# Moving PSUM evacuation to VectorE with an in-place residual, and moving the low-half split and the bias add to GpSimd

A Trainium2 kernel in raw Bass, reviewed for correctness before it was run.

## The reference

~~~python
import numpy as np
import jax
import jax.numpy as jnp
def _softmax(x, axis=-1):
    return jax.nn.softmax(x, axis=axis)
def _gelu(x):
    return jax.nn.gelu(x, approximate=True)
def _silu(x):
    return jax.nn.silu(x)
def _sigmoid(x):
    return jax.nn.sigmoid(x)
def _layernorm(x, axis=-1, eps=1e-5):
    m = jnp.mean(x, axis=axis, keepdims=True)
    v = jnp.var(x, axis=axis, keepdims=True)
    return (x - m) / jnp.sqrt(v + eps)
def _scatter_add(tgt, idx, src, axis=0):
    return tgt.at[idx].add(src)
def _segment_sum(src, seg, n):
    return jax.ops.segment_sum(src, seg, n)
kernel_name = 'mk_conv_preact_d1_conv_nchw512_e32413'
def setup_inputs(seed: int = 0):
    np.random.seed(seed)
    _w = jnp.asarray
    def _rec_inputs():
        import jax
        import jax.numpy as jnp
        _gk = jax.random.key(seed)
        x = -8.268e-05 + 0.9999 * jax.random.normal(jax.random.fold_in(_gk, 1), (32, 512, 56, 56), jnp.float32)
        return x
    x = _rec_inputs()
    def _L0_conv_setup():
        import jax, jax.numpy as jnp
        import numpy as np
        EPS = 1e-05
        B, CIN, COUT, H, W = (32, 512, 512, 56, 56)
        K = 4
        A = 32
        key = jax.random.key(seed)
        ks = jax.random.split(key, 16)
        s = lambda fan: 1.0 / np.sqrt(fan)
        return {'x': jax.random.normal(ks[0], (B, CIN, H, W), jnp.float32), 'fc_w': jax.random.normal(ks[1], (A, CIN), jnp.float32) * s(CIN), 'abn_g': jnp.ones((A,), jnp.float32), 'abn_b': jnp.zeros((A,), jnp.float32), 'abn_m': jax.random.normal(ks[2], (A,), jnp.float32) * 0.1, 'abn_v': jax.random.uniform(ks[3], (A,), jnp.float32, 0.5, 1.5), 'ch_w': jax.random.normal(ks[4], (CIN, A), jnp.float32) * s(A), 'ch_b': jnp.zeros((CIN,), jnp.float32), 'fl_w': jax.random.normal(ks[5], (COUT, A), jnp.float32) * s(A), 'fl_b': jnp.zeros((COUT,), jnp.float32), 'kn_w': jax.random.normal(ks[6], (K, A), jnp.float32) * s(A), 'kn_b': jnp.zeros((K,), jnp.float32), 'weight': jax.random.normal(ks[7], (K, COUT, CIN), jnp.float32) * s(CIN), 'bn_g': jnp.ones((COUT,), jnp.float32), 'bn_b': jnp.zeros((COUT,), jnp.float32), 'bn_m': jax.random.normal(ks[8], (COUT,), jnp.float32) * 0.1, 'bn_v': jax.random.uniform(ks[9], (COUT,), jnp.float32, 0.5, 1.5)}
    _L0_conv_all = _L0_conv_setup()
    _L0_conv_in = {k: v for k, v in _L0_conv_all.items() if k in ('fc_w', 'abn_g', 'abn_b', 'abn_m', 'abn_v', 'ch_w', 'ch_b', 'fl_w', 'fl_b', 'kn_w', 'kn_b', 'weight', 'bn_g', 'bn_b', 'bn_m', 'bn_v', )}
    del _L0_conv_all
    return {
        "x": x,
        "L0_conv_fc_w": _L0_conv_in["fc_w"],
        "L0_conv_abn_g": _L0_conv_in["abn_g"],
        "L0_conv_abn_b": _L0_conv_in["abn_b"],
        "L0_conv_abn_m": _L0_conv_in["abn_m"],
        "L0_conv_abn_v": _L0_conv_in["abn_v"],
        "L0_conv_ch_w": _L0_conv_in["ch_w"],
        "L0_conv_ch_b": _L0_conv_in["ch_b"],
        "L0_conv_fl_w": _L0_conv_in["fl_w"],
        "L0_conv_fl_b": _L0_conv_in["fl_b"],
        "L0_conv_kn_w": _L0_conv_in["kn_w"],
        "L0_conv_kn_b": _L0_conv_in["kn_b"],
        "L0_conv_weight": _L0_conv_in["weight"],
        "L0_conv_bn_g": _L0_conv_in["bn_g"],
        "L0_conv_bn_b": _L0_conv_in["bn_b"],
        "L0_conv_bn_m": _L0_conv_in["bn_m"],
        "L0_conv_bn_v": _L0_conv_in["bn_v"],
    }
def reference(x, L0_conv_fc_w, L0_conv_abn_g, L0_conv_abn_b, L0_conv_abn_m, L0_conv_abn_v, L0_conv_ch_w, L0_conv_ch_b, L0_conv_fl_w, L0_conv_fl_b, L0_conv_kn_w, L0_conv_kn_b, L0_conv_weight, L0_conv_bn_g, L0_conv_bn_b, L0_conv_bn_m, L0_conv_bn_v):
    import jax
    import jax.numpy as jnp
    def _L0_conv_ref(x, fc_w, abn_g, abn_b, abn_m, abn_v, ch_w, ch_b, fl_w, fl_b, kn_w, kn_b, weight, bn_g, bn_b, bn_m, bn_v):
        import jax, jax.numpy as jnp
        import numpy as np
        EPS = 1e-05
        B, CIN, COUT, H, W = (32, 512, 512, 56, 56)
        K = 4
        A = 32
        pooled = jnp.mean(x, axis=(2, 3))
        h = pooled @ fc_w.T
        h = (h - abn_m) * (abn_g / jnp.sqrt(abn_v + EPS)) + abn_b
        h = jax.nn.relu(h)
        ch_att = jax.nn.sigmoid(h @ ch_w.T + ch_b)
        fl_att = jax.nn.sigmoid(h @ fl_w.T + fl_b)
        kn_att = jax.nn.softmax(h @ kn_w.T + kn_b, axis=1)
        agg_w = jnp.einsum('bk,koc->boc', kn_att, weight)
        xm = x * ch_att[:, :, None, None]
        y = jnp.einsum('bchw,boc->bohw', xm, agg_w)
        y = y * fl_att[:, :, None, None]
        inv = bn_g / jnp.sqrt(bn_v + EPS)
        y = (y - bn_m[None, :, None, None]) * inv[None, :, None, None] + bn_b[None, :, None, None]
        return y
    def _gn(v, G=32, eps=1e-5):
        B_, C_, H_, W_ = v.shape
        g = v.reshape(B_, G, C_ // G, H_, W_)
        m = jnp.mean(g, axis=(2, 3, 4), keepdims=True)
        s = jnp.var(g, axis=(2, 3, 4), keepdims=True)
        return ((g - m) / jnp.sqrt(s + eps)).reshape(v.shape)
    def _ln_c(v, eps=1e-6):
        m = jnp.mean(v, axis=1, keepdims=True)
        s = jnp.var(v, axis=1, keepdims=True)
        return (v - m) / jnp.sqrt(s + eps)
    def _ln_t(v, eps=1e-5):
        m = jnp.mean(v, axis=-1, keepdims=True)
        s = jnp.var(v, axis=-1, keepdims=True)
        return (v - m) / jnp.sqrt(s + eps)
    def _to_tokens(v):
        B_, C_, H_, W_ = v.shape
        return v.reshape(B_, C_, H_ * W_).transpose(0, 2, 1)
    def _from_tokens(t, like):
        B_, C_, H_, W_ = like.shape
        return t.transpose(0, 2, 1).reshape(B_, C_, H_, W_)
    x = x + _L0_conv_ref(_gn(x), L0_conv_fc_w, L0_conv_abn_g, L0_conv_abn_b, L0_conv_abn_m, L0_conv_abn_v, L0_conv_ch_w, L0_conv_ch_b, L0_conv_fl_w, L0_conv_fl_b, L0_conv_kn_w, L0_conv_kn_b, L0_conv_weight, L0_conv_bn_g, L0_conv_bn_b, L0_conv_bn_m, L0_conv_bn_v)
    return x
_drawn_inputs = setup_inputs
def setup_inputs(seed=0):
    import zlib
    import numpy as np
    out = dict(_drawn_inputs(seed))
    spreads = {'L0_conv_abn_g': (1.0, 0.6),
     'L0_conv_abn_b': (0.0, 0.8),
     'L0_conv_ch_b': (0.0, 0.8),
     'L0_conv_fl_b': (0.0, 0.8),
     'L0_conv_kn_b': (0.0, 0.566),
     'L0_conv_bn_g': (1.0, 0.2),
     'L0_conv_bn_b': (0.0, 0.1)}
    factors = {'L0_conv_fc_w': 8.0,
     'L0_conv_abn_m': 3.408,
     'L0_conv_abn_v': 8.0,
     'L0_conv_ch_w': 8.0,
     'L0_conv_fl_w': 8.0,
     'L0_conv_kn_w': 4.593}
    for name, (base, spread) in spreads.items():
        noise = np.random.default_rng([zlib.crc32(name.encode()), seed]).standard_normal(out[name].shape)
        drawn = base * np.exp(spread * noise) if base else spread * noise
        out[name] = jnp.asarray(drawn.astype(out[name].dtype))
    for name, factor in factors.items():
        out[name] = (out[name] * factor).astype(out[name].dtype)
    return out
~~~

## The kernel before

This version passed the check below.

~~~python
import concourse.bass as bass
from concourse import mybir
from contextlib import ExitStack
P = 128
GROUP = 16
HIDDEN = 32
KERNELS = 4
CHUNKS = 7
RING = 2 * CHUNKS
BANKS = 7
X_SCALE = 256.0
W_TOP = 2.0 ** 15
GN_EPS = 1e-5
BN_EPS = 1e-5
def columns(ct):
    sizes = [("fc", ct * HIDDEN), ("heads", (2 * ct + KERNELS) * HIDDEN), ("head_bias", 2 * ct + KERNELS),
             ("bn_v", ct), ("abn_v", HIDDEN), ("abn_g", HIDDEN), ("abn_b", HIDDEN), ("abn_m", HIDDEN),
             ("bn_g", ct), ("bn_b", ct), ("bn_m", ct), ("group", P), ("ident", P)]
    at, where = 0, {}
    for name, n in sizes:
        where[name] = (at, at + n)
        at += n
    return where, at
class Turn:
    def __init__(self, engine, i):
        self.engine, self.i, self.known = engine, i, {}
    def at(self, per_turn, c):
        if isinstance(self.i, int):
            return self.i * per_turn + c
        if per_turn not in self.known:
            self.known[per_turn] = self.engine.snap(self.i * per_turn)
        return self.known[per_turn] + c
def build(nc, x, wt, par, out):
    f32, f16 = mybir.dt.float32, mybir.dt.float16
    ALU, ACT, AX = mybir.AluOpType, mybir.ActivationFunctionType, mybir.AxisListType
    B, C, HW = x.shape
    CT = C // P
    COLS = HW // CHUNKS
    TURNS = B // 2
    HEADS = 2 * CT + KERNELS
    where, n_par = columns(CT)
    x_d = x.rearrange("b (t p) n -> b p t n", p=P)
    out_d = out.rearrange("b (t p) n -> b p t n", p=P)
    ctx = ExitStack()
    with ctx:
        def sb(name, shape, dt=f32):
            return ctx.enter_context(nc.sbuf_tensor(name, shape, dt))
        def sem(name):
            return ctx.enter_context(nc.semaphore(name))
        xs = sb("x_ring", [P, RING, CT, COLS])
        xn = sb("x_norm", [P, 2, CT, COLS])
        xhi = sb("x_hi", [P, 2, CT, COLS], f16)
        xlo = sb("x_lo", [P, 2, CT, COLS], f16)
        y = sb("y", [P, 2, CT, COLS])
        w = sb("weight", [P, KERNELS, CT, C])
        mix = sb("mixed_weight", [P, CT, C])
        whi = sb("w_hi", [P, 2, CT, C], f16)
        wlo = sb("w_lo", [P, 2, CT, C], f16)
        pa = sb("params", [P, n_par])
        ones = sb("ones", [P, P])
        bst = sb("chunk_stats", [P, 2, CT, CHUNKS, 6])
        mv = sb("mean_var", [P, CT, 2])
        gm = sb("group_mean", [P, CT])
        dev = sb("mean_deviation", [P, CT])
        spread = sb("spread", [P, CT])
        ve = sb("var_eps", [P, CT])
        ln = sb("ln_var", [P, CT])
        r0 = sb("rstd_guess", [P, CT])
        tmp = sb("newton", [P, CT])
        rstd = sb("rstd", [P, CT])
        nscale = sb("norm_scale", [P, 2, CT])
        nbias = sb("norm_bias", [P, 2, CT])
        pooled = sb("pooled", [P, CT])
        fcp = sb("fc_pooled", [P, CT, HIDDEN])
        hid = sb("hidden", [P, HIDDEN])
        prod = sb("head_products", [P, HEADS, HIDDEN])
        z = sb("logits", [P, HEADS])
        kmax = sb("kernel_max", [P, 1])
        ez = sb("exp_logits", [P, HEADS])
        sig = sb("sigmoids", [P, 2 * CT])
        ksum = sb("kernel_sum", [P, 1])
        katt = sb("kernel_att", [P, KERNELS])
        catt = sb("channel_att_scaled", [P, CT])
        oscale = sb("out_scale", [P, 2, CT])
        V36 = CT + HIDDEN
        v_all = sb("bn_vars", [P, V36])
        ln_all = sb("bn_ln", [P, V36])
        r_all = sb("bn_guess", [P, V36])
        t_all = sb("bn_newton", [P, V36])
        rs_all = sb("bn_rstd", [P, V36])
        inv = sb("bn_scale", [P, CT])
        arow = sb("abn_scale", [P, HIDDEN])
        obias = sb("out_bias", [P, CT])
        wsum = sb("weight_abs_sums", [P, KERNELS])
        wsum1 = sb("weight_abs_sum", [P, 1])
        wtop = sb("weight_top", [1, 1])
        wall = sb("weight_top_all", [P, 1])
        wscale = sb("weight_scale", [P, 1])
        unscale = sb("weight_unscale", [P, 1])
        acc = [ctx.enter_context(nc.psum_tensor(f"product_{k}", [P, 512], f32)) for k in range(BANKS)]
        small = ctx.enter_context(nc.psum_tensor("small", [P, 512], f32))
        gmean_p, gvar_p, hid_p = small[:, 0:CT], small[:, 8:8 + CT], small[:, 256:256 + CT * HIDDEN]
        top_row, top_all = small[0:1, 64:64 + P], small[:, 200:201]
        y_free = y[:, :, :, :].rearrange("p a t n -> p (a t n)")[:, 0:CT * C]
        def p_(name):
            return pa[:, where[name][0]:where[name][1]]
        params_in = sem("params_in")
        weight_in = [sem(f"weight_in_{k}") for k in range(KERNELS)]
        chunk_in = [sem(f"chunk_in_{k}") for k in range(RING)]
        chunk_out = [sem(f"chunk_out_{k}") for k in range(RING)]
        order = sem("vector_order")
        stats_done = sem("stats_done")
        wsum_ready = sem("wsum_ready")
        catt_ready = sem("catt_ready")
        first_w_ready = sem("first_w_ready")
        wtop_ready = sem("wtop_ready")
        const_ready = sem("const_ready")
        means_ready = sem("means_ready")
        spread_ready = sem("spread_ready")
        var_ready = sem("var_ready")
        norm_ready = sem("norm_ready")
        pooled_ready = sem("pooled_ready")
        logits_ready = sem("logits_ready")
        att_ready = sem("att_ready")
        mix_ready = sem("mix_ready")
        first_mix_ready = sem("first_mix_ready")
        wlo_ready = sem("wlo_ready")
        lo_ready = sem("lo_ready")
        add_done = sem("add_done")
        ln_ready = sem("ln_ready")
        guess_ready = sem("guess_ready")
        exp_ready = sem("exp_ready")
        mix0_ready = sem("mix0_ready")
        whi_ready = sem("whi_ready")
        abs_done = sem("abs_done")
        first_whi_ready = sem("first_whi_ready")
        xn_ready = sem("xn_ready")
        hi_ready = sem("hi_ready")
        evac_done = sem("evac_done")
        mm_done = sem("mm_done")
        top_moved = sem("top_moved")
        gmean_done = sem("gmean_done")
        gvar_done = sem("gvar_done")
        hid_done = sem("hid_done")
        block = ctx.enter_context(nc.Block())
        NORM_AHEAD, SPLIT_AHEAD = 2, 1
        @block.sync
        def _(sp):
            def load(b, slot):
                n = slot % CHUNKS
                sp.dma_start(xs[:, slot], x_d[b, :, :, n * COLS:(n + 1) * COLS]).then_inc(chunk_in[slot], 16)
            sp.dma_start(pa[:, :], par).then_inc(params_in, 16)
            for slot in range(RING):
                if slot == CHUNKS + 2:
                    for k in range(KERNELS):
                        sp.dma_start(w[:, k], wt[:, k]).then_inc(weight_in[k], 16)
                load(slot // CHUNKS, slot)
            def body(i, last):
                turn = Turn(sp, i)
                for s in range(RING):
                    n = s % CHUNKS
                    b = 2 * i + s // CHUNKS
                    sp.wait_ge(add_done, turn.at(2 * RING, 4 + 2 * (s + 1)))
                    sp.dma_start(out_d[b, :, :, n * COLS:(n + 1) * COLS], xs[:, s]).then_inc(chunk_out[s], 16)
                    if not last:
                        sp.wait_ge(chunk_out[s], turn.at(16, 16))
                        load(b + 2, s)
            with sp.Fori(0, TURNS - 1) as i:
                body(i, False)
            body(TURNS - 1, True)
            for s in range(RING):
                sp.wait_ge(chunk_out[s], 16 * TURNS)
        @block.scalar
        def _(act):
            def norm(turn, f, t):
                u = f // CHUNKS % 2
                if t == 0:
                    act.wait_ge(norm_ready, turn.at(2, f // CHUNKS + 1))
                    if f >= 2 or not isinstance(turn.i, int):
                        act.wait_ge(lo_ready, turn.at(RING, f - 1))
                ins = nc.scalar.activation(xn[:, f % 2, t], xs[:, f % RING, t], ACT.Identity,
                                           bias=nbias[:, u, t:t + 1], scale=nscale[:, u, t:t + 1])
                if t == CT - 1:
                    ins.then_inc(xn_ready, 1)
            def split(turn, f):
                act.wait_ge(xn_ready, turn.at(RING, f + 1))
                nc.scalar.activation(xhi[:, f % 2], xn[:, f % 2], ACT.Copy).then_inc(hi_ready, 1)
            def evacuate(turn, s, t):
                k = 4 * s + t
                u = s // CHUNKS
                act.wait_ge(mm_done, turn.at(4 * RING, k + 1))
                if t % 2 == 0:
                    act.wait_ge(add_done, turn.at(2 * RING, 2 * s + t // 2 + 1))
                nc.scalar.activation(y[:, s % 2, t], acc[k % BANKS][:, 0:COLS], ACT.Identity,
                                     bias=obias[:, t:t + 1], scale=oscale[:, u, t:t + 1]).then_inc(evac_done, 1)
            def guess(turn, b):
                act.wait_ge(var_ready, turn.at(2, b + 1))
                nc.scalar.activation(ln[:, :], ve[:, :], ACT.Ln).then_inc(ln_ready, 1)
                act.wait_ge(ln_ready, turn.at(2, b + 2))
                nc.scalar.activation(r0[:, :], ln[:, :], ACT.Exp, scale=-0.5).then_inc(guess_ready, 1)
            def exponentials(turn, b):
                act.wait_ge(logits_ready, turn.at(2, b + 1))
                nc.scalar.activation(ez[:, :], z[:, :], ACT.Exp, scale=-1.0).then_inc(exp_ready, 1)
            def first_mix(turn, b):
                act.wait_ge(att_ready, turn.at(2, b + 1))
                if b or not isinstance(turn.i, int):
                    act.wait_ge(wlo_ready, turn.at(2, b))
                nc.scalar.activation(mix[:, :, :], w[:, 0], ACT.Copy, scale=katt[:, 0:1]).then_inc(mix0_ready, 1)
            def split_weight(turn, b):
                act.wait_ge(mix_ready, turn.at(2, b))
                for t in range(CT):
                    nc.scalar.activation(whi[:, b % 2, t], mix[:, t], ACT.Copy,
                                         scale=catt[:, t:t + 1]).then_inc(whi_ready, 1)
            act.preload_act_table_set("natural_log_exp_and_others")
            act.sem_inc(evac_done, BANKS)
            start = Turn(act, 0)
            act.wait_ge(const_ready, 2)
            nc.scalar.activation(ln_all[:, :], v_all[:, :], ACT.Ln).then_inc(ln_ready, 1)
            act.wait_ge(ln_ready, 1)
            nc.scalar.activation(r_all[:, :], ln_all[:, :], ACT.Exp, scale=-0.5).then_inc(guess_ready, 1)
            guess(start, 0)
            for t in range(CT):
                norm(start, 0, t)
            split(start, 0)
            for k in range(KERNELS):
                act.wait_ge(weight_in[k], 16)
                if k:
                    act.wait_ge(abs_done, k)
                nc.scalar.activation(y_free, w[:, k], ACT.Abs, accum_out=wsum[:, k:k + 1]).then_inc(abs_done, 1)
                if k == 0:
                    exponentials(start, 0)
                if k == 1:
                    first_mix(start, 0)
            for t in range(CT):
                norm(start, 1, t)
            act.wait_ge(catt_ready, 1)
            for o in range(CT):
                cols = slice(o * P, (o + 1) * P)
                act.wait_ge(first_mix_ready, o + 1)
                for t in range(CT):
                    ins = nc.scalar.activation(whi[:, 0, t, cols], mix[:, t, cols], ACT.Copy, scale=catt[:, t:t + 1])
                    ins.then_inc(whi_ready if o == 0 else first_whi_ready, 1)
            def body(i, last):
                turn = Turn(act, i)
                for s in range(RING):
                    n, b = s % CHUNKS, s // CHUNKS + 1
                    prepare = not (last and b == 2)
                    for t in range(CT):
                        if t == 0 and not (last and s + SPLIT_AHEAD >= RING):
                            split(turn, s + SPLIT_AHEAD)
                        evacuate(turn, s, t)
                        if not (last and s + NORM_AHEAD >= RING):
                            norm(turn, s + NORM_AHEAD, t)
                        if prepare:
                            if (n, t) == (3, 0):
                                guess(turn, b)
                            if (n, t) == (4, 0):
                                exponentials(turn, b)
                            if (n, t) == (4, 1):
                                first_mix(turn, b)
                            if (n, t) == (5, 2):
                                split_weight(turn, b)
            with act.Fori(0, TURNS - 1) as i:
                body(i, False)
            body(TURNS - 1, True)
        @block.vector
        def _(dve):
            done = [0]
            def step(ins):
                done[0] += 1
                ins.then_inc(order, 1)
            def after(turn):
                dve.wait_ge(order, turn.at(2 * STEPS, done[0]))
            STEPS = 24 + CT
            def stats(turn, f, t):
                if t == 0:
                    dve.wait_ge(chunk_in[f % RING], turn.at(16, 16 * (f // RING + 1)))
                ins = nc.vector.bn_stats(bst[:, f // CHUNKS % 2, t, f % CHUNKS], xs[:, f % RING, t])
                if t == CT - 1:
                    ins.then_inc(stats_done, 1)
            def split(turn, f):
                dve.wait_ge(hi_ready, turn.at(RING, f + 1))
                nc.vector.tensor_tensor(xlo[:, f % 2], xn[:, f % 2], xhi[:, f % 2], ALU.subtract).then_inc(lo_ready, 1)
            def add(turn, s, half):
                dve.wait_ge(evac_done, turn.at(4 * RING, BANKS + 4 * s + 2 * half + 2))
                two = slice(2 * half, 2 * half + 2)
                nc.vector.tensor_tensor(xs[:, s, two], xs[:, s, two], y[:, s % 2, two], ALU.add).then_inc(add_done, 1)
            def newton(turn, r, guess_, v, t):
                step(nc.vector.tensor_tensor(t, guess_, guess_, ALU.mult))
                after(turn)
                step(nc.vector.tensor_tensor(t, t, v, ALU.mult))
                after(turn)
                step(nc.vector.tensor_scalar(t, t, -0.5, 1.5, ALU.mult, ALU.add))
                after(turn)
                step(nc.vector.tensor_tensor(r, guess_, t, ALU.mult))
                after(turn)
            def stats_complete(turn, b):
                dve.wait_ge(stats_done, turn.at(RING, CHUNKS * (b + 1)))
            def channel_means(turn, b):
                for t in range(CT):
                    ins = nc.vector.bn_aggr(mv[:, t], bst[:, b % 2, t].rearrange("p c k -> p (c k)"))
                ins.then_inc(means_ready, 1)
            def group_spread(turn, b):
                dve.wait_ge(means_ready, turn.at(2, b + 1))
                dve.wait_ge(gmean_done, turn.at(2, b + 1))
                step(nc.vector.tensor_tensor(dev[:, :], mv[:, :, 0], gmean_p, ALU.subtract))
                step(nc.vector.tensor_copy(gm[:, :], gmean_p))
                after(turn)
                step(nc.vector.tensor_tensor(spread[:, :], dev[:, :], dev[:, :], ALU.mult))
                after(turn)
                nc.vector.tensor_tensor(spread[:, :], spread[:, :], mv[:, :, 1], ALU.add).then_inc(spread_ready, 1)
            def group_var(turn, b):
                dve.wait_ge(gvar_done, turn.at(2, b + 1))
                nc.vector.tensor_scalar(ve[:, :], gvar_p, GN_EPS, None, ALU.add).then_inc(var_ready, 1)
            def norms(turn, b):
                u = b % 2
                dve.wait_ge(guess_ready, turn.at(2, b + 2))
                newton(turn, rstd[:, :], r0[:, :], ve[:, :], tmp[:, :])
                step(nc.vector.tensor_scalar(nscale[:, u], rstd[:, :], X_SCALE, None, ALU.mult))
                step(nc.vector.tensor_tensor(pooled[:, :], dev[:, :], rstd[:, :], ALU.mult))
                after(turn)
                nc.vector.scalar_tensor_tensor(out=nbias[:, u], in0=gm[:, :], scalar=-1.0, in1=nscale[:, u],
                                               op0=ALU.mult, op1=ALU.mult).then_inc(norm_ready, 1)
                nc.vector.tensor_tensor(fcp[:, :, :], p_("fc").rearrange("p (t a) -> p t a", t=CT),
                                        pooled[:, :].unsqueeze(2).to_broadcast([P, CT, HIDDEN]),
                                        ALU.mult).then_inc(pooled_ready, 1)
            def logits(turn, b):
                dve.wait_ge(hid_done, turn.at(2, b + 1))
                step(nc.vector.tensor_reduce(hid[:, :], hid_p.rearrange("p (t a) -> p a t", a=HIDDEN), AX.X, ALU.add))
                after(turn)
                step(nc.vector.tensor_tensor(hid[:, :], hid[:, :], p_("abn_m"), ALU.subtract))
                after(turn)
                step(nc.vector.tensor_tensor(hid[:, :], hid[:, :], arow[:, :], ALU.mult))
                after(turn)
                step(nc.vector.tensor_tensor(hid[:, :], hid[:, :], p_("abn_b"), ALU.add))
                after(turn)
                step(nc.vector.scalar_tensor_tensor(out=prod[:, :, :],
                                                    in0=hid[:, :].unsqueeze(1).to_broadcast([P, HEADS, HIDDEN]),
                                                    scalar=0.0, in1=p_("heads").rearrange("p (j a) -> p j a", a=HIDDEN),
                                                    op0=ALU.max, op1=ALU.mult))
                after(turn)
                step(nc.vector.tensor_reduce(z[:, :], prod[:, :, :], AX.X, ALU.add))
                after(turn)
                step(nc.vector.tensor_tensor(z[:, :], z[:, :], p_("head_bias"), ALU.add))
                after(turn)
                step(nc.vector.reduce_max(kmax[:, :], z[:, 2 * CT:HEADS], AX.X))
                after(turn)
                nc.vector.tensor_scalar(z[:, 2 * CT:HEADS], z[:, 2 * CT:HEADS], kmax[:, 0:1], -1.0,
                                        ALU.subtract, ALU.mult).then_inc(logits_ready, 1)
            def attentions(turn, b):
                dve.wait_ge(exp_ready, turn.at(2, b + 1))
                step(nc.vector.tensor_scalar(sig[:, :], ez[:, 0:2 * CT], 1.0, None, ALU.add))
                step(nc.vector.reduce_sum(ksum[:, :], ez[:, 2 * CT:HEADS], AX.X))
                after(turn)
                step(nc.vector.reciprocal(sig[:, :], sig[:, :]))
                step(nc.vector.reciprocal(ksum[:, :], ksum[:, :]))
                after(turn)
                nc.vector.tensor_scalar(katt[:, :], ez[:, 2 * CT:HEADS], ksum[:, 0:1], None,
                                        ALU.mult).then_inc(att_ready, 1)
            def scaled_attentions(turn, b):
                after(turn)
                step(nc.vector.tensor_tensor(oscale[:, b % 2], sig[:, CT:2 * CT], inv[:, :], ALU.mult))
                return nc.vector.tensor_scalar(catt[:, :], sig[:, 0:CT], wscale[:, 0:1], None, ALU.mult)
            def mix_kernel(turn, b, k):
                if k == 1:
                    dve.wait_ge(att_ready, turn.at(2, b + 1))
                    dve.wait_ge(mix0_ready, turn.at(2, b + 1))
                else:
                    after(turn)
                ins = nc.vector.scalar_tensor_tensor(out=mix[:, :, :], in0=w[:, k], scalar=katt[:, k:k + 1],
                                                     in1=mix[:, :, :], op0=ALU.mult, op1=ALU.add)
                if k == KERNELS - 1:
                    ins.then_inc(mix_ready, 1)
                else:
                    step(ins)
            def split_weight(turn, b, t):
                if t == 0:
                    dve.wait_ge(mix_ready, turn.at(2, b))
                dve.wait_ge(whi_ready, turn.at(2 * CT, CT * b + t + 1))
                ins = nc.vector.scalar_tensor_tensor(out=wlo[:, b % 2, t], in0=mix[:, t], scalar=catt[:, t:t + 1],
                                                     in1=whi[:, b % 2, t], op0=ALU.mult, op1=ALU.subtract)
                if t == CT - 1:
                    ins.then_inc(wlo_ready, 1)
                else:
                    step(ins)
            start = Turn(dve, 0)
            dve.sem_inc(add_done, 4)
            nc.vector.memset(ones[:, :], 1.0).then_inc(const_ready, 1)
            dve.wait_ge(params_in, 16)
            nc.vector.tensor_scalar(v_all[:, :], pa[:, where["bn_v"][0]:where["abn_v"][1]], BN_EPS, None,
                                    ALU.add).then_inc(const_ready, 1)
            dve.wait_ge(guess_ready, 1)
            newton(start, rs_all[:, :], r_all[:, :], v_all[:, :], t_all[:, :])
            step(nc.vector.tensor_tensor(inv[:, :], p_("bn_g"), rs_all[:, 0:CT], ALU.mult))
            step(nc.vector.tensor_tensor(arow[:, :], p_("abn_g"), rs_all[:, CT:V36], ALU.mult))
            after(start)
            step(nc.vector.tensor_tensor(obias[:, :], p_("bn_m"), inv[:, :], ALU.mult))
            after(start)
            step(nc.vector.tensor_tensor(obias[:, :], p_("bn_b"), obias[:, :], ALU.subtract))
            for f in range(CHUNKS):
                for t in range(CT):
                    stats(start, f, t)
            stats_complete(start, 0)
            channel_means(start, 0)
            group_spread(start, 0)
            for t in range(CT):
                stats(start, CHUNKS, t)
            group_var(start, 0)
            stats(start, CHUNKS + 1, 0)
            norms(start, 0)
            stats(start, CHUNKS + 1, 1)
            stats(start, CHUNKS + 1, 2)
            logits(start, 0)
            stats(start, CHUNKS + 1, 3)
            attentions(start, 0)
            split(start, 0)
            def first_mix(o):
                cols = slice(o * P, (o + 1) * P)
                if o == 0:
                    dve.wait_ge(att_ready, 1)
                    dve.wait_ge(mix0_ready, 1)
                for k in range(1, KERNELS):
                    if k > 1:
                        after(start)
                    if o == 0:
                        dve.wait_ge(weight_in[k], 16)
                    ins = nc.vector.scalar_tensor_tensor(out=mix[:, :, cols], in0=w[:, k, :, cols],
                                                         scalar=katt[:, k:k + 1], in1=mix[:, :, cols],
                                                         op0=ALU.mult, op1=ALU.add)
                    if k == KERNELS - 1:
                        ins.then_inc(first_mix_ready, 1)
                    else:
                        step(ins)
            def first_split(o):
                cols = slice(o * P, (o + 1) * P)
                dve.wait_ge(first_mix_ready, o + 1)
                for t in range(CT):
                    if o == 0:
                        dve.wait_ge(whi_ready, t + 1)
                    else:
                        dve.wait_ge(first_whi_ready, CT * (o - 1) + t + 1)
                    ins = nc.vector.scalar_tensor_tensor(out=wlo[:, 0, t, cols], in0=mix[:, t, cols],
                                                         scalar=catt[:, t:t + 1], in1=whi[:, 0, t, cols],
                                                         op0=ALU.mult, op1=ALU.subtract)
                    if t == CT - 1:
                        ins.then_inc(first_w_ready, 1)
                    elif (o, t) == (0, 0):
                        ins.then_inc(wlo_ready, 1)
                    else:
                        step(ins)
            first_mix(0)
            first_mix(1)
            dve.wait_ge(abs_done, KERNELS)
            nc.vector.reduce_sum(wsum1[:, :], wsum[:, :], AX.X).then_inc(wsum_ready, 1)
            dve.wait_ge(top_moved, 1)
            nc.vector.reduce_max(wtop[:, :], top_row, AX.X).then_inc(wtop_ready, 1)
            dve.wait_ge(top_moved, 2)
            step(nc.vector.tensor_scalar(wall[:, :], top_all, 1e-30, None, ALU.max))
            after(start)
            step(nc.vector.reciprocal(wscale[:, :], wall[:, :]))
            step(nc.vector.tensor_scalar(unscale[:, :], wall[:, :], 1.0 / (W_TOP * X_SCALE), None, ALU.mult))
            after(start)
            step(nc.vector.tensor_scalar(wscale[:, :], wscale[:, :], W_TOP, None, ALU.mult))
            step(nc.vector.tensor_scalar(inv[:, :], inv[:, :], unscale[:, 0:1], None, ALU.mult))
            scaled_attentions(start, 0).then_inc(catt_ready, 1)
            dve.wait_ge(catt_ready, 1)
            for o in range(CT):
                if o > 1:
                    first_mix(o)
                first_split(o)
            for t in range(CT):
                stats(start, CHUNKS + 2, t)
            before = done[0]
            def stats_at(s, t):
                u, n = divmod(s, CHUNKS)
                near, far = CHUNKS * (u + 1), CHUNKS * (u + 2)
                whole = {(0, 0): near + 3, (0, 2): near + 4, (1, 0): near + 5, (1, 3): near + 6,
                         (2, 2): far, (4, 0): far + 1, (6, 2): far + 2}
                return [(whole[n, t], tile) for tile in range(CT)] if (n, t) in whole else []
            def body(i, last):
                turn = Turn(dve, i)
                done[0] = before
                for s in range(RING):
                    n, b = s % CHUNKS, s // CHUNKS + 1
                    prepare = not (last and b == 2)
                    for t in range(CT):
                        if t == 0 and s:
                            if prepare and n == 2:
                                stats_complete(turn, b)
                            add(turn, s - 1, 1)
                        for f, tile in stats_at(s, t):
                            if not (last and f >= RING):
                                stats(turn, f, tile)
                        if prepare and (n, t) == (3, 1):
                            norms(turn, b)
                        if prepare and (n, t) == (4, 1):
                            attentions(turn, b)
                            step(scaled_attentions(turn, b))
                        if t == 1 and not (last and s + SPLIT_AHEAD >= RING):
                            split(turn, s + SPLIT_AHEAD)
                        if t == 2:
                            add(turn, s, 0)
                        if prepare:
                            if (n, t) == (2, 0):
                                channel_means(turn, b)
                            if (n, t) == (2, 1):
                                group_spread(turn, b)
                            if (n, t) == (3, 0):
                                group_var(turn, b)
                            if (n, t) == (3, 3):
                                logits(turn, b)
                            if (n, t) in ((4, 2), (5, 0), (5, 1)):
                                mix_kernel(turn, b, {(4, 2): 1, (5, 0): 2, (5, 1): 3}[n, t])
                            if (n, t) in ((5, 3), (6, 0)):
                                for j in {3: (0, 1), 0: (2, 3)}[t]:
                                    split_weight(turn, b, j)
                    if s == CHUNKS - 1:
                        assert done[0] - before == STEPS, done[0] - before
                add(turn, RING - 1, 1)
            with dve.Fori(0, TURNS - 1) as i:
                body(i, False)
            body(TURNS - 1, True)
        @block.tensor
        def _(pe):
            def group_mean(turn, b):
                pe.wait_ge(means_ready, turn.at(2, b + 1))
                nc.tensor.matmul(gmean_p, p_("group"), mv[:, :, 0], start=True, stop=True).then_inc(gmean_done, 1)
            def group_var(turn, b):
                pe.wait_ge(spread_ready, turn.at(2, b + 1))
                nc.tensor.matmul(gvar_p, p_("group"), spread[:, :], start=True, stop=True).then_inc(gvar_done, 1)
            def hidden(turn, b):
                pe.wait_ge(pooled_ready, turn.at(2, b + 1))
                nc.tensor.matmul(hid_p, ones[:, :], fcp[:, :, :].rearrange("p t a -> p (t a)"),
                                 start=True, stop=True).then_inc(hid_done, 1)
            start = Turn(pe, 0)
            pe.wait_ge(params_in, 16)
            pe.wait_ge(const_ready, 1)
            group_mean(start, 0)
            group_var(start, 0)
            hidden(start, 0)
            pe.wait_ge(wsum_ready, 1)
            nc.tensor.matmul(top_row, wsum1[:, 0:1], p_("ident"), start=True, stop=True).then_inc(top_moved, 1)
            pe.wait_ge(wtop_ready, 1)
            nc.tensor.matmul(top_all, ones[0:1, :], wtop[0:1, 0:1], start=True, stop=True).then_inc(top_moved, 1)
            def product(turn, s, o):
                k = 4 * s + o
                u = s // CHUNKS
                if o == 0:
                    if s % CHUNKS == 0:
                        pe.wait_ge(wlo_ready, turn.at(2, u + 1))
                    pe.wait_ge(lo_ready, turn.at(RING, s + 1))
                if s == 0:
                    pe.wait_ge(first_w_ready, o + 1)
                pe.wait_ge(evac_done, turn.at(4 * RING, k + 1))
                bank = acc[k % BANKS][:, 0:COLS]
                cols = slice(o * P, (o + 1) * P)
                for t in range(CT):
                    hi, lo = xhi[:, s % 2, t], xlo[:, s % 2, t]
                    nc.tensor.matmul(bank, whi[:, u, t, cols], hi, start=(t == 0), stop=False)
                    nc.tensor.matmul(bank, whi[:, u, t, cols], lo, start=False, stop=False)
                    ins = nc.tensor.matmul(bank, wlo[:, u, t, cols], hi, start=False, stop=(t == CT - 1))
                ins.then_inc(mm_done, 1)
            def body(i, last):
                turn = Turn(pe, i)
                for s in range(RING):
                    n, b = s % CHUNKS, s // CHUNKS + 1
                    prepare = not (last and b == 2)
                    for o in range(CT):
                        product(turn, s, o)
                        if prepare and (n, o) == (2, 1):
                            group_mean(turn, b)
                        if prepare and (n, o) == (2, 3):
                            group_var(turn, b)
                        if prepare and (n, o) == (3, 2):
                            hidden(turn, b)
            with pe.Fori(0, TURNS - 1) as i:
                body(i, False)
            body(TURNS - 1, True)
def kernel(x, L0_conv_fc_w, L0_conv_abn_g, L0_conv_abn_b, L0_conv_abn_m, L0_conv_abn_v, L0_conv_ch_w, L0_conv_ch_b,
           L0_conv_fl_w, L0_conv_fl_b, L0_conv_kn_w, L0_conv_kn_b, L0_conv_weight, L0_conv_bn_g, L0_conv_bn_b,
           L0_conv_bn_m, L0_conv_bn_v):
    import numpy as np
    import concourse.bacc as bacc
    from concourse.bass_utils import run_bass_kernel_spmd
    x = np.asarray(x)
    B, C, H, W = x.shape
    CT = C // P
    where, n_par = columns(CT)
    f = np.float32
    par = np.zeros((P, n_par), f)
    def put(name, a):
        a = np.asarray(a)
        lo, hi = where[name]
        par[:, lo:hi] = a.reshape(-1, hi - lo)
    def by_channel(a):
        a = np.asarray(a)
        return np.swapaxes(a.reshape(CT, P, *a.shape[1:]), 0, 1)
    def everywhere(a):
        a = np.asarray(a)
        return np.broadcast_to(a, (P, *a.shape))
    put("fc", by_channel(np.asarray(L0_conv_fc_w).T))
    put("heads", np.concatenate([by_channel(L0_conv_ch_w), by_channel(L0_conv_fl_w), everywhere(L0_conv_kn_w)], 1))
    put("head_bias", np.concatenate([by_channel(L0_conv_ch_b), by_channel(L0_conv_fl_b), everywhere(L0_conv_kn_b)], 1))
    for name, a in (("g", L0_conv_abn_g), ("b", L0_conv_abn_b), ("m", L0_conv_abn_m), ("v", L0_conv_abn_v)):
        put("abn_" + name, everywhere(a))
    for name, a in (("g", L0_conv_bn_g), ("b", L0_conv_bn_b), ("m", L0_conv_bn_m), ("v", L0_conv_bn_v)):
        put("bn_" + name, by_channel(a))
    put("group", np.kron(np.eye(P // GROUP, dtype=f), np.full((GROUP, GROUP), 1.0 / GROUP, f)))
    put("ident", np.eye(P, dtype=f))
    wt = np.ascontiguousarray(np.asarray(L0_conv_weight).reshape(KERNELS, C, CT, P).transpose(3, 0, 2, 1))
    nc = bacc.Bacc("TRN2", target_bir_lowering=False, num_devices=1)
    arrays = {"x": np.ascontiguousarray(x.reshape(B, C, H * W)), "wt": wt, "par": par}
    args = [nc.dram_tensor(n, a.shape, mybir.dt.from_np(a.dtype), kind="ExternalInput").ap() for n, a in arrays.items()]
    out = nc.dram_tensor("out", (B, C, H * W), mybir.dt.float32, kind="ExternalOutput").ap()
    build(nc, *args, out)
    r = run_bass_kernel_spmd(nc, [arrays], core_ids=[0])
    return r.results[0]["out"].reshape(B, C, H, W)
~~~

## The change

The change rebalances the steady-state loop. ScalarE keeps only the normalisation, the fp16 high half and the attention work. GpSimd computes the fp16 low half and adds the output bias into the resident x tile. VectorE then finishes each output tile with one `scalar_tensor_tensor`, which scales the PSUM product and adds the biased x in place, so the `y` buffer and the separate add pass disappear. `mm_done`, `evac_done`, `biased` and `obias_ready` carry the new handshakes.

~~~diff
--- before.py
+++ after.py
@@ -50,9 +50,9 @@
         xs = sb("x_ring", [P, RING, CT, COLS])
         xn = sb("x_norm", [P, 2, CT, COLS])
         xhi = sb("x_hi", [P, 2, CT, COLS], f16)
         xlo = sb("x_lo", [P, 2, CT, COLS], f16)
-        y = sb("y", [P, 2, CT, COLS])
+        scratch = sb("abs_scratch", [P, CT * C])
         w = sb("weight", [P, KERNELS, CT, C])
         mix = sb("mixed_weight", [P, CT, C])
         whi = sb("w_hi", [P, 2, CT, C], f16)
         wlo = sb("w_lo", [P, 2, CT, C], f16)
@@ -100,9 +100,8 @@
         acc = [ctx.enter_context(nc.psum_tensor(f"product_{k}", [P, 512], f32)) for k in range(BANKS)]
         small = ctx.enter_context(nc.psum_tensor("small", [P, 512], f32))
         gmean_p, gvar_p, hid_p = small[:, 0:CT], small[:, 8:8 + CT], small[:, 256:256 + CT * HIDDEN]
         top_row, top_all = small[0:1, 64:64 + P], small[:, 200:201]
-        y_free = y[:, :, :, :].rearrange("p a t n -> p (a t n)")[:, 0:CT * C]
         def p_(name):
             return pa[:, where[name][0]:where[name][1]]
         params_in = sem("params_in")
         weight_in = [sem(f"weight_in_{k}") for k in range(KERNELS)]
@@ -125,9 +124,10 @@
         mix_ready = sem("mix_ready")
         first_mix_ready = sem("first_mix_ready")
         wlo_ready = sem("wlo_ready")
         lo_ready = sem("lo_ready")
-        add_done = sem("add_done")
+        obias_ready = sem("obias_ready")
+        biased = sem("biased")
         ln_ready = sem("ln_ready")
         guess_ready = sem("guess_ready")
         exp_ready = sem("exp_ready")
         mix0_ready = sem("mix0_ready")
@@ -159,9 +159,9 @@
                 turn = Turn(sp, i)
                 for s in range(RING):
                     n = s % CHUNKS
                     b = 2 * i + s // CHUNKS
-                    sp.wait_ge(add_done, turn.at(2 * RING, 4 + 2 * (s + 1)))
+                    sp.wait_ge(evac_done, turn.at(4 * RING, BANKS + 4 * (s + 1)))
                     sp.dma_start(out_d[b, :, :, n * COLS:(n + 1) * COLS], xs[:, s]).then_inc(chunk_out[s], 16)
                     if not last:
                         sp.wait_ge(chunk_out[s], turn.at(16, 16))
                         load(b + 2, s)
@@ -181,19 +181,13 @@
                 ins = nc.scalar.activation(xn[:, f % 2, t], xs[:, f % RING, t], ACT.Identity,
                                            bias=nbias[:, u, t:t + 1], scale=nscale[:, u, t:t + 1])
                 if t == CT - 1:
                     ins.then_inc(xn_ready, 1)
-            def split(turn, f):
+            def split(turn, f, first=False):
                 act.wait_ge(xn_ready, turn.at(RING, f + 1))
+                if not first:
+                    act.wait_ge(mm_done, turn.at(4 * RING, 4 * f))
                 nc.scalar.activation(xhi[:, f % 2], xn[:, f % 2], ACT.Copy).then_inc(hi_ready, 1)
-            def evacuate(turn, s, t):
-                k = 4 * s + t
-                u = s // CHUNKS
-                act.wait_ge(mm_done, turn.at(4 * RING, k + 1))
-                if t % 2 == 0:
-                    act.wait_ge(add_done, turn.at(2 * RING, 2 * s + t // 2 + 1))
-                nc.scalar.activation(y[:, s % 2, t], acc[k % BANKS][:, 0:COLS], ACT.Identity,
-                                     bias=obias[:, t:t + 1], scale=oscale[:, u, t:t + 1]).then_inc(evac_done, 1)
             def guess(turn, b):
                 act.wait_ge(var_ready, turn.at(2, b + 1))
                 nc.scalar.activation(ln[:, :], ve[:, :], ACT.Ln).then_inc(ln_ready, 1)
                 act.wait_ge(ln_ready, turn.at(2, b + 2))
@@ -211,23 +205,22 @@
                 for t in range(CT):
                     nc.scalar.activation(whi[:, b % 2, t], mix[:, t], ACT.Copy,
                                          scale=catt[:, t:t + 1]).then_inc(whi_ready, 1)
             act.preload_act_table_set("natural_log_exp_and_others")
-            act.sem_inc(evac_done, BANKS)
             start = Turn(act, 0)
             act.wait_ge(const_ready, 2)
             nc.scalar.activation(ln_all[:, :], v_all[:, :], ACT.Ln).then_inc(ln_ready, 1)
             act.wait_ge(ln_ready, 1)
             nc.scalar.activation(r_all[:, :], ln_all[:, :], ACT.Exp, scale=-0.5).then_inc(guess_ready, 1)
             guess(start, 0)
             for t in range(CT):
                 norm(start, 0, t)
-            split(start, 0)
+            split(start, 0, True)
             for k in range(KERNELS):
                 act.wait_ge(weight_in[k], 16)
                 if k:
                     act.wait_ge(abs_done, k)
-                nc.scalar.activation(y_free, w[:, k], ACT.Abs, accum_out=wsum[:, k:k + 1]).then_inc(abs_done, 1)
+                nc.scalar.activation(scratch[:, :].rearrange("p (t n) -> p t n", t=CT), w[:, k], ACT.Abs, accum_out=wsum[:, k:k + 1]).then_inc(abs_done, 1)
                 if k == 0:
                     exponentials(start, 0)
                 if k == 1:
                     first_mix(start, 0)
@@ -247,9 +240,8 @@
                     prepare = not (last and b == 2)
                     for t in range(CT):
                         if t == 0 and not (last and s + SPLIT_AHEAD >= RING):
                             split(turn, s + SPLIT_AHEAD)
-                        evacuate(turn, s, t)
                         if not (last and s + NORM_AHEAD >= RING):
                             norm(turn, s + NORM_AHEAD, t)
                         if prepare:
                             if (n, t) == (3, 0):
@@ -277,15 +269,15 @@
                     dve.wait_ge(chunk_in[f % RING], turn.at(16, 16 * (f // RING + 1)))
                 ins = nc.vector.bn_stats(bst[:, f // CHUNKS % 2, t, f % CHUNKS], xs[:, f % RING, t])
                 if t == CT - 1:
                     ins.then_inc(stats_done, 1)
-            def split(turn, f):
-                dve.wait_ge(hi_ready, turn.at(RING, f + 1))
-                nc.vector.tensor_tensor(xlo[:, f % 2], xn[:, f % 2], xhi[:, f % 2], ALU.subtract).then_inc(lo_ready, 1)
-            def add(turn, s, half):
-                dve.wait_ge(evac_done, turn.at(4 * RING, BANKS + 4 * s + 2 * half + 2))
-                two = slice(2 * half, 2 * half + 2)
-                nc.vector.tensor_tensor(xs[:, s, two], xs[:, s, two], y[:, s % 2, two], ALU.add).then_inc(add_done, 1)
+            def evacuate(turn, s, t):
+                k = 4 * s + t
+                dve.wait_ge(mm_done, turn.at(4 * RING, 4 + k + 1))
+                dve.wait_ge(biased, turn.at(4 * RING, k + 1))
+                nc.vector.scalar_tensor_tensor(out=xs[:, s, t], in0=acc[k % BANKS][:, 0:COLS],
+                                               scalar=oscale[:, s // CHUNKS, t:t + 1], in1=xs[:, s, t],
+                                               op0=ALU.mult, op1=ALU.add).then_inc(evac_done, 1)
             def newton(turn, r, guess_, v, t):
                 step(nc.vector.tensor_tensor(t, guess_, guess_, ALU.mult))
                 after(turn)
                 step(nc.vector.tensor_tensor(t, t, v, ALU.mult))
@@ -383,9 +375,9 @@
                     ins.then_inc(wlo_ready, 1)
                 else:
                     step(ins)
             start = Turn(dve, 0)
-            dve.sem_inc(add_done, 4)
+            dve.sem_inc(evac_done, BANKS)
             nc.vector.memset(ones[:, :], 1.0).then_inc(const_ready, 1)
             dve.wait_ge(params_in, 16)
             nc.vector.tensor_scalar(v_all[:, :], pa[:, where["bn_v"][0]:where["abn_v"][1]], BN_EPS, None,
                                     ALU.add).then_inc(const_ready, 1)
@@ -395,9 +387,9 @@
             step(nc.vector.tensor_tensor(arow[:, :], p_("abn_g"), rs_all[:, CT:V36], ALU.mult))
             after(start)
             step(nc.vector.tensor_tensor(obias[:, :], p_("bn_m"), inv[:, :], ALU.mult))
             after(start)
-            step(nc.vector.tensor_tensor(obias[:, :], p_("bn_b"), obias[:, :], ALU.subtract))
+            nc.vector.tensor_tensor(obias[:, :], p_("bn_b"), obias[:, :], ALU.subtract).then_inc(obias_ready, 1)
             for f in range(CHUNKS):
                 for t in range(CT):
                     stats(start, f, t)
             stats_complete(start, 0)
@@ -412,9 +404,8 @@
             stats(start, CHUNKS + 1, 2)
             logits(start, 0)
             stats(start, CHUNKS + 1, 3)
             attentions(start, 0)
-            split(start, 0)
             def first_mix(o):
                 cols = slice(o * P, (o + 1) * P)
                 if o == 0:
                     dve.wait_ge(att_ready, 1)
@@ -483,24 +474,16 @@
                 for s in range(RING):
                     n, b = s % CHUNKS, s // CHUNKS + 1
                     prepare = not (last and b == 2)
                     for t in range(CT):
-                        if t == 0 and s:
-                            if prepare and n == 2:
-                                stats_complete(turn, b)
-                            add(turn, s - 1, 1)
                         for f, tile in stats_at(s, t):
                             if not (last and f >= RING):
                                 stats(turn, f, tile)
                         if prepare and (n, t) == (3, 1):
                             norms(turn, b)
                         if prepare and (n, t) == (4, 1):
                             attentions(turn, b)
                             step(scaled_attentions(turn, b))
-                        if t == 1 and not (last and s + SPLIT_AHEAD >= RING):
-                            split(turn, s + SPLIT_AHEAD)
-                        if t == 2:
-                            add(turn, s, 0)
                         if prepare:
                             if (n, t) == (2, 0):
                                 channel_means(turn, b)
                             if (n, t) == (2, 1):
@@ -513,12 +496,36 @@
                                 mix_kernel(turn, b, {(4, 2): 1, (5, 0): 2, (5, 1): 3}[n, t])
                             if (n, t) in ((5, 3), (6, 0)):
                                 for j in {3: (0, 1), 0: (2, 3)}[t]:
                                     split_weight(turn, b, j)
+                        if prepare and (n, t) == (1, 3):
+                            stats_complete(turn, b)
+                        evacuate(turn, s, t)
                     if s == CHUNKS - 1:
                         assert done[0] - before == STEPS, done[0] - before
-                add(turn, RING - 1, 1)
             with dve.Fori(0, TURNS - 1) as i:
+                body(i, False)
+            body(TURNS - 1, True)
+        @block.gpsimd
+        def _(pool):
+            def split(turn, f):
+                pool.wait_ge(hi_ready, turn.at(RING, f + 1))
+                nc.gpsimd.tensor_tensor(xlo[:, f % 2], xn[:, f % 2], xhi[:, f % 2], ALU.subtract).then_inc(lo_ready, 1)
+            def add_bias(f):
+                for t in range(CT):
+                    nc.gpsimd.tensor_scalar(xs[:, f % RING, t], xs[:, f % RING, t], obias[:, t:t + 1], None,
+                                            ALU.add).then_inc(biased, 1)
+            start = Turn(pool, 0)
+            pool.wait_ge(obias_ready, 1)
+            split(start, 0)
+            add_bias(0)
+            def body(i, last):
+                turn = Turn(pool, i)
+                for s in range(RING):
+                    if not (last and s + SPLIT_AHEAD >= RING):
+                        split(turn, s + SPLIT_AHEAD)
+                        add_bias(s + SPLIT_AHEAD)
+            with pool.Fori(0, TURNS - 1) as i:
                 body(i, False)
             body(TURNS - 1, True)
         @block.tensor
         def _(pe):
@@ -532,8 +539,9 @@
                 pe.wait_ge(pooled_ready, turn.at(2, b + 1))
                 nc.tensor.matmul(hid_p, ones[:, :], fcp[:, :, :].rearrange("p t a -> p (t a)"),
                                  start=True, stop=True).then_inc(hid_done, 1)
             start = Turn(pe, 0)
+            pe.sem_inc(mm_done, 4)
             pe.wait_ge(params_in, 16)
             pe.wait_ge(const_ready, 1)
             group_mean(start, 0)
             group_var(start, 0)
~~~

## The check

The check is the build for the chip, then a run in the instruction-level simulator with its race detector on. The run must end, and the outputs must be finite and agree with the reference within bounds. The ways it can end:

A. it passes
B. a data race: two accesses to the same memory (SBUF, PSUM or DRAM) that nothing orders, a PSUM bank conflict among them
C. a semaphore race: a wait that different increments can meet, or an increment or clear that is not ordered with a wait and can change what the wait sees
D. deadlock or hang: instructions wait on each other for ever, whether the build finds the cycle, the simulator stops, or the run times out
E. NaN or inf turns up in an output or on the way
F. wrong values: finite, but they differ from the reference by more than the check allows
G. a read of memory that was never written or still holds another tile's data, or an access out of bounds
H. the build refuses the kernel: no space, an operand or instruction that the hardware rules do not allow, or a check of the builder such as low-precision accumulation
I. the chip stops the program with an error

## The review, before the run

Sizes: CT=4, COLS=448, RING=14, BANKS=7, TURNS=16. One turn makes 56 products.

**x_ring in place (riskiest).** Slot f now has five kinds of access: load, `bn_stats` and `norm` reads, Pool `add_bias`, DVE `evacuate`, store.
- `add_bias(f)` follows `split(f)` on Pool, which waits `hi_ready` f+1. ScalarE's high split waited `xn_ready` f+1, so all four `norm(f)` reads are done.
- `norm(f)` waited `norm_ready`, which VectorE raises only after `stats_complete` for that image. Statistics and normalisation therefore see unbiased x.
- `evacuate` waits `biased` at k+1, and Pool increments once per tile in k order.
- SP waits `BANKS + 4 * (s + 1)` on `evac_done`, exactly seven preloaded plus four per chunk. Reload still waits `chunk_out`.

**mm_done offset.** `pe.sem_inc(mm_done, 4)` shifts the count.
- ScalarE's split of f waits 4f, meaning 4(f-1) products, so chunk f-2 is finished with `xhi[f%2]`. f=1 is met by the preload alone.
- VectorE waits 4+k+1, exactly product k.
- Both hold in later turns with stride 56. All increments are on PE in order.

**xlo and xn.** Pool's write of `xlo[f%2]` inherits ScalarE's `mm_done` wait through `hi_ready`. `norm(f)` waits `lo_ready` f-1, so Pool has finished reading `xn` and `xhi` of chunk f-2. `lo_ready` now has Pool as its only producer.

**PSUM.** Product k waits `evac_done` at k+1. With the preload of 7 this means evacuation k-7 is complete, so the bank is free. The `small` bank's order is unchanged. The new instruction has one PSUM input, which the Trainium skill's PSUM page permits.

**oscale, now written and read on VectorE.** The skill's VectorE page warns that a same-engine read-after-write needs a semaphore. Here `evacuate` waits `mm_done`. The image's first product waited `wlo_ready`, raised by a VectorE instruction after the `oscale` write. In the first image `catt_ready` also intervenes. The two halves alternate by image, so a write never goes to the half that the current image's evacuations read.

**Order lost with the ScalarE evacuation.** `whi` reuse is covered by the new `mm_done` wait in `split`. The early `wlo_ready` at `(o, t) == (0, 0)` could let ScalarE's `first_mix` overwrite `mix`. It also waits `att_ready` 2, which VectorE raises after every `first_split`.

**Deadlock, traced through a prepared image.**
- PE `group_mean` after product (2,1) needs `channel_means`, issued before evacuation (2,0).
- VectorE `norms` at (3,1) needs ScalarE `guess` at (3,0). Before that, ScalarE needs chunk 2's products and Pool's split 3, both earlier.
- `hidden` follows product (3,2), which needs evacuation index 7, that is (1,3). VectorE reaches `logits` at (3,3) after (3,2).
- `mix_ready` at (5,1), `split_weight` at (5,2) and `wlo_ready` at (6,0) precede the products of chunk 7.
- Next-turn statistics only touch slots evacuated earlier: slot 0 at s=2, slot 6 at s=8.
- Pool waits only on `hi_ready` and `obias_ready`. No cycle remains.

**Step counter.** Removing the `obias` step lowers `before` and the increments alike. The body still makes 3+6+8+4+2+2+3 = 28 = `STEPS`. `stats_complete` at (1,3) follows the four `near + 6` statistics and precedes `channel_means`.

**Tail.** On the last turn Pool and ScalarE stop at chunk 13. `biased` ends at 896 and `evac_done` at 903, matching the last waits.

**Space, shapes, numerics.** `scratch` is 8192 bytes against 14336 for `y`. Its 4×512 view matches `w[:, k]`, and the Abs passes stay serial through `abs_done`. Pool touches only SBUF. Output is (x + obias) + oscale·acc, a harmless reassociation in fp32. `obias` uses `inv` before the `unscale` multiply, as before.

**Least trusted place:** the in-place handover of `xs` from ScalarE through Pool to VectorE. Pool's mixed fp32/fp16 subtract is a smaller doubt.

A 88%, B 4%, C 1%, D 2%, E 0.5%, F 1.5%, G 0.5%, H 2%, I 0.5%

Forecast: A.

## The result

The version passed the check. It also gave the right result on a Trainium2 chip.

## An earlier try

An earlier version of this change failed with a data race:

~~~text
RaceCondition: Single-core race (core 0)
WRITE(x_hi) without proper synchronization with prior op READ(x_hi) which is PE instruction #10166, but this WRITE is only synchronized with PE instructions through #10127.
Prior Instruction I-2957 :  PE Matmult out=[dt.float32@product_6_set:[[512, 128], [1, 448]]] in=[dt.float16@x_hi_set+1792:[[3584, 128], [1, 448]], dt.float16@w_lo_set+2432:[[4096, 128], [1, 128]]] start_tensor_calc=False stop_tensor_calc=False tile_size=(128, 128) tile_position=(0, 0) 
Current Instruction I-621 : ACT Activation wait:S[xn_ready]>=212 out=[dt.float16@x_hi_set+1792:[[3584, 128], [1, 1792]]] in=[dt.float32@x_norm_set+1792:[[3584, 128], [1, 1792]], 0, 1, 0] func=ActivationFunctionType.Copy  update:S[hi_ready]++1
~~~

From that version to this one:

~~~diff
--- before.py
+++ after.py
@@ -182,10 +182,10 @@
                                            bias=nbias[:, u, t:t + 1], scale=nscale[:, u, t:t + 1])
                 if t == CT - 1:
                     ins.then_inc(xn_ready, 1)
-            def split(turn, f):
+            def split(turn, f, first=False):
                 act.wait_ge(xn_ready, turn.at(RING, f + 1))
-                if f >= 2 or not isinstance(turn.i, int):
-                    act.wait_ge(mm_done, turn.at(4 * RING, 4 * (f - 1)))
+                if not first:
+                    act.wait_ge(mm_done, turn.at(4 * RING, 4 * f))
                 nc.scalar.activation(xhi[:, f % 2], xn[:, f % 2], ACT.Copy).then_inc(hi_ready, 1)
             def guess(turn, b):
                 act.wait_ge(var_ready, turn.at(2, b + 1))
@@ -214,7 +214,7 @@
             guess(start, 0)
             for t in range(CT):
                 norm(start, 0, t)
-            split(start, 0)
+            split(start, 0, True)
             for k in range(KERNELS):
                 act.wait_ge(weight_in[k], 16)
                 if k:
@@ -272,7 +272,7 @@
                     ins.then_inc(stats_done, 1)
             def evacuate(turn, s, t):
                 k = 4 * s + t
-                dve.wait_ge(mm_done, turn.at(4 * RING, k + 1))
+                dve.wait_ge(mm_done, turn.at(4 * RING, 4 + k + 1))
                 dve.wait_ge(biased, turn.at(4 * RING, k + 1))
                 nc.vector.scalar_tensor_tensor(out=xs[:, s, t], in0=acc[k % BANKS][:, 0:COLS],
                                                scalar=oscale[:, s // CHUNKS, t:t + 1], in1=xs[:, s, t],
@@ -475,8 +475,6 @@
                     n, b = s % CHUNKS, s // CHUNKS + 1
                     prepare = not (last and b == 2)
                     for t in range(CT):
-                        if prepare and (n, t) == (2, 0):
-                            stats_complete(turn, b)
                         for f, tile in stats_at(s, t):
                             if not (last and f >= RING):
                                 stats(turn, f, tile)
@@ -499,6 +497,8 @@
                             if (n, t) in ((5, 3), (6, 0)):
                                 for j in {3: (0, 1), 0: (2, 3)}[t]:
                                     split_weight(turn, b, j)
+                        if prepare and (n, t) == (1, 3):
+                            stats_complete(turn, b)
                         evacuate(turn, s, t)
                     if s == CHUNKS - 1:
                         assert done[0] - before == STEPS, done[0] - before
@@ -540,6 +540,7 @@
                 nc.tensor.matmul(hid_p, ones[:, :], fcp[:, :, :].rearrange("p t a -> p (t a)"),
                                  start=True, stop=True).then_inc(hid_done, 1)
             start = Turn(pe, 0)
+            pe.sem_inc(mm_done, 4)
             pe.wait_ge(params_in, 16)
             pe.wait_ge(const_ready, 1)
             group_mean(start, 0)
~~~

## Why

The riskiest place was `xhi`, and the earlier try shows why. In the version before the change, `evacuate` stood on ScalarE. It waited on `mm_done`, so ScalarE had already seen chunk s-1 finish before `split(s+1)` overwrote the same half of `xhi`. Moving `evacuate` to VectorE took that wait away, so `split` needs its own.

The earlier try had a wait with the right threshold, `4 * (f - 1)` products, under the guard `if f >= 2 or not isinstance(turn.i, int):`. That guard skips f=1 whenever the turn index is a Python int. Skipping f=1 is right only in the first turn, but the loop's turns, the first among them, use a register, and inside `body` the int belongs to the peeled call `body(TURNS - 1, True)`. There f=1 occurs too, because `SPLIT_AHEAD` is 1.

The report fits exactly. `S[xn_ready]>=212` is 14·15 + 2, which is turn 15 and f=1. The prior read has `x_hi` offset 1792 (half 1), `w_lo` offset 2432 (u=1, t=0, o=3) and bank 6. Only s=13, product 55, has all three. Through turn 14, PE issues 5 start matmuls, 15·672 product matmuls and 15·6 preparation matmuls, 10175 in all. #10166 is the third of that turn's last product. #10127 is the end of product 51, the count that `split(14)` of turn 14 had waited for.

The passing version waits always, except in `split(start, 0, True)`: `act.wait_ge(mm_done, turn.at(4 * RING, 4 * f))`. With `pe.sem_inc(mm_done, 4)` the threshold is the same number of products. In turn 0, f=1 asks for 4 and is met by the preload alone. In turn 15 it asks for 844, which is all 840 products of the earlier turns.

`evacuate` carries the same offset, `4 + k + 1`. Without that 4 it could read a bank up to four products early (not run).

`xlo` inherits this wait. Pool waits on `hi_ready`, which follows ScalarE's wait. `norm` still has the int guard, but in the body its f is s+2, so `f >= 2` always holds.

In `x_ring`, Pool's `add_bias(f)` follows the `hi_ready` wait of `split(f)`, so statistics and normalisation have read the slot first. VectorE waits on `biased` at k+1. The store waits on `BANKS + 4 * (s + 1)`. Dropping the `biased` wait would leave two engines writing one tile unordered (not run).

PSUM banks are safe because product k waits on `evac_done` at k+1. The preload of 7 makes that evacuation k-7. Preload and evacuations both come from VectorE.

`oscale` is written and read on VectorE. For prepared images, `after(turn)` in `mix_kernel` at (5, 0) waits on the order count that includes the `oscale` step, before the image's first evacuation.

Two things are not settled. The earlier report names only the first race, and `stats_complete` moved to (1, 3) in the same edit. Its own increments precede it in either place, so nothing shown says that move was needed.

## On a chip

A simulator pass leaves real timing open, but this version also gave the right result on a Trainium2 chip; how many runs that covers is not shown. Whether the move to GpSimd saves time is not shown either: the Trainium skill's GPSIMD page puts its two-input elementwise work at about half VectorE's rate.

## The review in hindsight

The forecast was right. The deciding step was the `mm_done` count: "ScalarE's split of f waits 4f, meaning 4(f-1) products", checked for f=1 in the first turn and for later turns with stride 56. That is the very wait whose absence in the peeled turn sank the earlier try. The review also saw that the ScalarE evacuation had carried an ordering that `split` must now supply, though it tied this to `whi` and closed `xhi` separately.

There is one small gap. It states that `norm(f)` waits on `lo_ready` without noting that this wait is still conditional on `f >= 2 or not isinstance(turn.i, int)`. The wait does hold in the peeled turn, because f there starts at 2, but that had to be counted. The chosen least trusted place, the `xs` handover, was sound; the earlier try puts the risk in `xhi`.

## What to carry to other kernels

When work moves to another engine, list the waits that leave with it and find which later writes on the old engine relied on them; here the `xhi` overwrite relied on the evacuation's wait. Check every conditional wait against the prologue, the loop and the peeled last trip separately, since a test for "not in the loop" is not a test for "first trip". Here the guard became an explicit `first` flag for the one prologue call, and the preload kept the threshold of the first loop trip above zero. Where a semaphore is preloaded, check that every other wait on it has moved by the same amount.
